# A change to a kernel

A Trainium2 kernel in raw Bass. Each change is traced through the code before it is run; then its result is given, and at the end why.

## The inputs

From the reference program:

~~~python
kernel_name = 'mk_adaln_attn_ffn_d1_seqx_r4_448bc6'
~~~

The reference program's inputs, by name, type and shape:

~~~text
x: float32 [32, 64, 1024]
itok_B_3_7: int32 [32]
itok_B_6_15: int32 [32]
L0_cond_weight: float32 [8, 1024, 1024]
L0_attn_w_qkv: float32 [3072, 1024]
L0_attn_q_ln_w: float32 [1024]
L0_attn_q_ln_b: float32 [1024]
L0_attn_k_ln_w: float32 [1024]
L0_attn_k_ln_b: float32 [1024]
L0_attn_w_out: float32 [1024, 1024]
L0_cond2_base_weight: float32 [1024, 1024]
L0_cond2_base_bias: float32 [1024]
L0_cond2_lora_A_w: float32 [32, 16, 1024]
L0_cond2_lora_B_w: float32 [32, 1024, 16]
L0_ffn_W: float32 [1024, 1024]
L0_ffn_b: float32 [1024]
L0_ffn_A: float32 [64, 1024]
L0_ffn_B: float32 [1024, 64]
L0_ffn_gate_w: float32 [4, 1024]
L0_ffn_gate_b: float32 [4]
~~~

## The kernel

This version passes the check below. Parts that the changes do not touch are left out, as marked.

~~~python
from contextlib import ExitStack
from functools import partial
import numpy as np
import concourse.bass as bass
from concourse import mybir
ALU = mybir.AluOpType
ACT = mybir.ActivationFunctionType
AX_X = mybir.AxisListType.X
F32 = mybir.dt.float32
F32R = mybir.dt.float32r
I32 = mybir.dt.int32
P = 128
MASKED = -3.0e38
CLIP = 8.0
LN_EPS = 1e-5
QUARTERS = 4
RAW_SLOTS = 6
Q, K, V, O, G, F = range(6)
def adaln_attention_ffn(nc, x, ids_expert, ids_lora, w_cond, w_qkv, q_w, q_b, k_w, k_b, w_out,
                        w_base, b_base, lora_a, lora_b, w_ffn, b_ffn, ffn_a, ffn_b, gate_w, gate_b, out):
    B, S, D = x.shape
    E = w_cond.shape[0]
    KC = D // P
    NT = B * S // P
    PAIRS = NT // 2
    HEADS = 32
    DH = D // HEADS
    QO = D // QUARTERS
    OB = QO // P
    HC = KC // 2
    PASSES = 2 * QUARTERS
    STEPS = PASSES * NT
    PACK = 8
    RANK = lora_a.shape[1]
    N_LORA = lora_a.shape[0]
    MAXR = ffn_a.shape[0]
    NG = gate_w.shape[0]
    AG = MAXR + NG
    R2 = 2 * RANK
    FCH = (D + AG) // 3
    FW = D + AG
    LT = B * RANK // P
    GT = KC + LT
    ADAPTER_TILES = {2 + 2 * a: a for a in range(LT)}
    COLUMN_TILES = {t: n for n, t in enumerate(t for t in range(GT) if t not in ADAPTER_TILES)}
    assert S * 2 == P and FCH * 3 == D + AG and 4 * R2 == P and 2 * MAXR == P and NG == 4
    assert OB == 2 and E * OB == NT and KC == 2 * HC
    assert D % 512 == 0 and NT % 2 == 0 and HEADS * S == 2048
    SCALE = float(DH) ** -0.5
    SLOPES = [float(np.float32(1.0) / np.float32(2.0) ** np.float32((h + 1) * 8.0 / HEADS)) for h in range(HEADS)]
# ... lines 51 to 53 left out
    wq_rows = w_qkv[0:D, :].rearrange("(o p) (h i) -> o h p i", p=P, h=2)
    x_halves = x.rearrange("b s d -> (b s) d").rearrange("(t p) (h i) -> t h p i", p=P, h=2)
    w_rows = {Q: w_qkv[0:D, :], K: w_qkv[D:2 * D, :], V: w_qkv[2 * D:3 * D, :], O: w_out, G: w_ffn}
    base_cols = w_base.rearrange("(k p) (i n) -> i p k n", p=P, n=P)
    lora_b_rows = lora_b.rearrange("n (o p) r -> n p o r", p=P)
    ffn_b_rows = ffn_b.rearrange("(o p) r -> p o r", p=P)
    def dram(name, chunked):
        return nc.dram_tensor(name, (NT, P, KC, P) if chunked else (NT, P, D), F32).ap()
    xT_d = dram("xT_d", True)
    cT_d = dram("cT_d", True)
    tr_d = {Q: dram("qT_d", True), K: dram("kT_d", True), V: dram("attT_d", True),
            O: dram("x1T_d", True)}
    g_d = nc.dram_tensor("g_d", (NT, R2, 2, FW), F32).ap()
    b_d = nc.dram_tensor("b_d", (FW,), F32).ap()
    act_src = {Q: cT_d, K: cT_d, V: cT_d, O: tr_d[V], F: tr_d[O]}
    with ExitStack() as ctx:
        def sb(name, shape, dt=F32, scope=ctx):
            return scope.enter_context(nc.sbuf_tensor(name, shape, dt))
        def sem(name):
            return ctx.enter_context(nc.semaphore(name))
        def sem2(name):
            return [sem(f"{name}{u}") for u in range(2)]
# ... lines 76 to 86 left out
        cond = ExitStack()
        wc = [sb(f"wc{h}", [P, E, HC, 2, QO], F32R, cond) for h in range(2)]
        x_st = sb("x_st", [P, 3, HC, 2, 2, S], F32R, cond)
        over_w = sb("over_w", [P, 2 * KC * (D + FW) + HEADS * S - 4 * E * HC * QO - 3 * HC * 2 * P], F32, cond)
        x_in = sb("x_in", [P, 3, HC, P], F32, cond)
        over_act = sb("over_act", [P, 5 * D - 3 * HC * P], F32, cond)
        x_tr = sb("x_tr", [P, 3, HC, P], F32, cond)
        c_part = sb("c_part", [P, NT, QO], F32, cond)
        wc_raw = sb("wc_raw", [P, RAW_SLOTS, HC, P], F32, cond)
        c_sum = sb("c_sum", [P, 2, QO], F32, cond)
        cT_sb = sb("cT_sb", [P, 2, OB, P], F32, cond)
# ... lines 98 to 151 left out
        def bank(name):
            return ctx.enter_context(nc.psum_tensor(name, [P, 512], F32))
# ... lines 154 to 158 left out
        ids_in, ident_ready, cols_in, cols_scaled, consts_ready = (
            sem(n) for n in ("ids_in", "ident_ready", "cols_in", "cols_scaled", "consts_ready"))
        x_loaded, xT_stored, xT_loaded = ([sem(f"{n}{r}") for r in range(3)] for n in ("x_loaded", "xT_stored", "xT_loaded"))
        x_turned = sem("x_turned")
        x_copied = sem2("x_copied")
        wc_loaded = [sem(f"wc_loaded{r}") for r in range(RAW_SLOTS)]
        wc_turned, wc_hi_ready, wc_lo_ready = (sem(n) for n in ("wc_turned", "wc_hi_ready", "wc_lo_ready"))
        xs_hi_ready, xs_lo_ready, cpair_done, c_low_ready, c_summed = (
            sem(n) for n in ("xs_hi_ready", "xs_lo_ready", "cpair_done", "c_low_ready", "c_summed"))
        c_ready, c_turned, cT_ready, cT_stored = (sem2(n) for n in ("c_ready", "c_turned", "cT_ready", "cT_stored"))
        w_loaded = sem("w_loaded")
# ... lines 170 to 195 left out
        def start(eng, counters):
            for counter in counters:
                eng.sem_inc(counter, 1)
        def over_steps(main, tail):
            for i in range(STEPS):
                main(i)
                if i >= 2 and place(i - 2)[1]:
                    tail(i - 2)
        def place(i):
            n, t = divmod(i, NT)
            return n // 2, n % 2, t, t % 2
        def c_tiles(i):
            q, _, t, _ = place(i)
            return PAIRS * q + t // 2
        def wc_blocks(i):
            n, t = divmod(i, NT)
            if t >= NT - 2:
                return ()
            first = NT * (n + 1) + (2 * t if t < 2 else t + 2)
            return (first, first + 1) if t < 2 else (first,)
        def wc_bank(g):
            return (xps[0], xps[1], wps[1])[g % 3]
        def wc_place(g):
            n, b = divmod(g, NT)
            if n == PASSES:
                o, h = divmod(b, 2)
                return tuple(w[:, HC * h:HC * (h + 1), o * P:(o + 1) * P] for w in (w0_hi, w0_lo))
            e, ob = divmod(b, OB)
            return tuple(wc[n % 2][:, e, :, a, ob * P:(ob + 1) * P] for a in range(2))
        def over_phases(eng, before, main, prep, tail, mid):
            for p in (Q, K, V, O):
                def pair(j):
                    main(p, 2 * j + 1, j, 1)
                    prep(p, j + 1)
                    tail(p, 2 * j, j, 0)
                    mid(p, 2 * j + 1, j, 1)
                    main(p, 2 * j + 2, j + 1, 0)
                    tail(p, 2 * j + 1, j, 1)
                    mid(p, 2 * j + 2, j + 1, 0)
                before(p)
                main(p, 0, 0, 0)
                prep(p, 0)
                if p != Q:
                    tail(p - 1, NT - 1, PAIRS - 1, 1)
                mid(p, 0, 0, 0)
                with eng.Fori(0, PAIRS - 2) as j:
                    pair(j)
                pair(PAIRS - 2)
                main(p, NT - 1, PAIRS - 1, 1)
                if p == O:
                    prep(p, KC)
                tail(p, NT - 2, PAIRS - 1, 0)
                mid(p, NT - 1, PAIRS - 1, 1)
        def over_combine(eng, main, tail):
            for t in range(GT):
                main(t, t // 2, t % 2)
                if t == 0:
                    tail(O, NT - 1, PAIRS - 1, 1)
        def over_last(eng, main, tail):
            def pair(j):
                main(2 * j + 1, j, 1)
                tail(2 * j, j, 0)
                main(2 * j + 2, j + 1, 0)
                tail(2 * j + 1, j, 1)
            main(0, 0, 0)
            with eng.Fori(0, PAIRS - 2) as j:
                pair(j)
            pair(PAIRS - 2)
            main(NT - 1, PAIRS - 1, 1)
            tail(NT - 2, PAIRS - 1, 0)
            tail(NT - 1, PAIRS - 1, 1)
        def uses(p, i):
            return PAIRS * min(p, G) + (GT // 2 if p == F else 0) + i
        def tiles_before(p):
            return NT * min(p, G) + (GT if p == F else 0)
        def acts_in(p, i, u):
            last = GT if p == F else 2 * i + u if p == G else -1
            adapters = sum(t % 2 == u and t <= last for t in ADAPTER_TILES)
            return 16 * (uses(p, i) + 1 + (P // RANK - 1) * adapters)
        def blocks(p, b):
            return KC * (p - 1) + b
        def nothing(*_):
            pass
        def loads(p, b):
            if p < O:
                return KC * (p - 1) + b + 1
            return KC * (p - 1) + 4 * (b + 1) if p == O else KC * (p + 2) + b + 1
        block = ctx.enter_context(nc.Block())
        @block.sync
        def _(sp):
            start(sp, from_one_sp)
            sp.dma_start(ids_sb[0:1, 0:B], ids_expert.rearrange("(a n) -> a n", a=1)).then_inc(ids_in, 16)
            sp.dma_start(ids_sb[0:1, B:2 * B], ids_lora.rearrange("(a n) -> a n", a=1)).then_inc(ids_in, 16)
            with nc.allow_non_contiguous_dma(reason="layer norm weights by column"):
                for n, col in enumerate((q_w, q_b, k_w, k_b)):
                    sp.dma_start(ln_cols[:, n, :], col.rearrange("(k p) -> p k", p=P)).then_inc(cols_in, 16)
            def load_block(g):
                if g >= NT * (PASSES + 1):
                    return
                n, b = divmod(g, NT)
                if g >= RAW_SLOTS:
                    sp.wait_ge(wc_turned, g - RAW_SLOTS + 1)
                rows = wq_rows[b // 2, b % 2, :, :] if n == PASSES else wc_rows[n // 2, n % 2, b // OB, b % OB, :, :]
                sp.dma_start(wc_raw[:, g % RAW_SLOTS, :, :].rearrange("p k n -> p (k n)"), rows).then_inc(wc_loaded[g % RAW_SLOTS], 16)
            def load_x(i):
                if i >= 3:
                    sp.wait_ge(x_turned, i - 2)
                _, h, t, _ = place(i)
                sp.dma_start(x_in[:, i % 3, :, :].rearrange("p k n -> p (k n)"), x_halves[t, h, :, :]).then_inc(x_loaded[i % 3], 16)
            def store_xT(i):
                _, h, t, u = place(i)
                sp.wait_ge(x_copied[u], i // 2 + 1)
                sp.dma_start(xT_d[t, :, HC * h:HC * (h + 1), :], x_tr[:, i % 3, :, :]).then_inc(xT_stored[i % 3], 16)
            def load_xT(i):
                if i < 2 * NT + 3:
                    for r in range(3):
                        sp.wait_ge(xT_stored[r], 16 * ((i - 1 - r) // 3 if i - 3 < 2 * NT else 0))
                sp.wait_ge(xs_lo_ready, i - 2)
                _, h, t, _ = place(i)
                sp.dma_start(x_tr[:, i % 3, :, :], xT_d[t, :, HC * h:HC * (h + 1), :]).then_inc(xT_loaded[i % 3], 16)
            def store_c(i):
                q, _, t, u = place(i)
                sp.wait_ge(cT_ready[u], c_tiles(i) + 2)
                sp.dma_start(cT_d[t, :, OB * q:OB * q + OB, :], cT_sb[:, u, :, :]).then_inc(cT_stored[u], 16)
            def step(i):
                if i >= 3 and place(i - 3)[1]:
                    store_c(i - 3)
                if i + 4 < 2 * NT:
                    load_x(i + 4)
                if i + 2 < 2 * NT:
                    store_xT(i + 2)
                if 2 * NT <= i + 5 < STEPS:
                    load_xT(i + 5)
                for g in wc_blocks(i):
                    load_block(g + RAW_SLOTS)
                if i == STEPS - NT:
                    load_w(K, 0)
                if i == STEPS - 8:
                    for w in range(2):
                        load_act(Q, w, 0, w)
            def load_w(p, b):
                if not (p == K and isinstance(b, int) and b == 0):
                    sp.wait_ge(w_turned[1], blocks(p, b))
                if isinstance(b, int) and b == KC:
                    sp.dma_start(w_raw[0:MAXR, :], ffn_a).then_inc(w_loaded, 16)
                    sp.dma_start(w_raw[MAXR:AG, :], gate_w).then_inc(w_loaded, 16)
                elif p == O:
                    for g in range(4):
                        src = w_out.rearrange("n (c g d) -> n g c d", g=4, d=DH)[bass.ds(b * P, P), g, :, :]
                        sp.dma_start(w_raw[:, g * KC * DH:(g + 1) * KC * DH].rearrange("p (c d) -> p c d", d=DH), src).then_inc(w_loaded, 16)
                else:
                    sp.dma_start(w_raw[:, :], w_rows[p][bass.ds(b * P, P), :]).then_inc(w_loaded, 16)
            def load_act(p, t, i, u):
                sp.wait_ge(act_lo_ready[u], uses(p, i))
                if p == F and not (isinstance(t, int) and t < 2):
                    sp.wait_ge(u_done, t - 1)
                if p == Q and isinstance(t, int) and t < 2:
                    sp.wait_ge(x_turned, 2 * NT)
                    sp.wait_ge(cT_stored[u], 16 * (PAIRS * (QUARTERS - 1) + 1) + 1)
                if p == O:
                    sp.wait_ge(tr_stored[u], 16 * (uses(V, i) + 1) + 1)
                if p == F:
                    sp.wait_ge(tr_stored[u], 16 * (uses(O, i) + 1) + 1)
                if p == G:
                    if t in COLUMN_TILES:
                        sp.dma_start(act_raw[:, u, :, :], base_cols[COLUMN_TILES[t], :, :, :]).then_inc(act_loaded[u], 16)
                        return
                    for n in range(P // RANK):
                        adapter = sp.value_load(ids_sb[0:1, bass.ds(B + P // RANK * ADAPTER_TILES[t] + n, 1)], min_val=0, max_val=N_LORA - 1)
                        sp.dma_start(act_raw[:, u, :, n * RANK:(n + 1) * RANK],
                                     lora_b_rows[bass.ds(adapter, 1), :, :, :].rearrange("a p o r -> p (a o) r")).then_inc(act_loaded[u], 16)
                    return
                sp.dma_start(act_raw[:, u, :, :].rearrange("p k n -> p (k n)"),
                             act_src[p][bass.ds(t, 1), :, :, :].rearrange("a p k n -> p (a k n)")).then_inc(act_loaded[u], 16)
            def load_lora_a(t):
                adapters = [sp.value_load(ids_sb[0:1, bass.ds(B + 2 * t + s, 1)], min_val=0, max_val=N_LORA - 1) for s in range(2)]
                if not (isinstance(t, int) and t == 0):
                    sp.wait_ge(la_turned, t)
                for s, n in enumerate(adapters):
                    sp.dma_start(la_raw[s * RANK:(s + 1) * RANK, :],
                                 lora_a[bass.ds(n, 1), :, :].rearrange("a r i -> (a r) i")).then_inc(la_loaded[s], 16)
            def load_lora_rows(t, i, u):
                if isinstance(t, int) and t < 2:
                    sp.wait_ge(g_stored, 16 * LT)
                    if t == 1:
                        sp.wait_ge(acc_done[2][1], GT // 2)
                else:
                    sp.wait_ge(acc_done[2][u], GT // 2 + i)
                for n in range(4):
                    sp.dma_start(gl_st[n * R2:(n + 1) * R2, 1 - u, :].bitcast(F32),
                                 g_d[bass.ds(t, 1), :, n % 2, :].rearrange("a r n -> (a r) n")).then_inc(gl_loaded[u], 16)
            def load_base_block(b):
                sp.wait_ge(w_turned[1], blocks(G, KC) + 1)
                if b:
                    sp.wait_ge(bias_step, 3 * b - 2)
                if b == KC:
                    sp.dma_start(w_raw[0:MAXR, :], ffn_a).then_inc(wb_loaded, 16)
                    sp.dma_start(w_raw[MAXR:AG, :], gate_w).then_inc(wb_loaded, 16)
                else:
                    sp.dma_start(w_raw[:, :], w_ffn[b * P:(b + 1) * P, :]).then_inc(wb_loaded, 16)
            def store_bias():
                sp.wait_ge(bias_col_ready, 2)
                with nc.allow_non_contiguous_dma(reason="a bias column to a row"):
                    sp.dma_start(b_d[AG:FW].rearrange("(k p) -> p k", p=P), bias_col[:, 0:KC]).then_inc(bias_stored, 16)
                    sp.dma_start(b_d[0:AG].rearrange("(p k) -> p k", k=1), bias_col[0:AG, KC:KC + 1]).then_inc(bias_stored, 16)
            def spread_bias():
                sp.wait_ge(bias_stored, 32)
                for w in range(2):
                    sp.wait_ge(tr_stored[w], 16 * uses(O, PAIRS) + 1)
                sp.dma_start(bias_row[:, :], b_d.partition_broadcast(P)).then_inc(bias_row_in, 16)
                for w in range(2):
                    sp.dma_start(ffn_b_nat[:, :, w * MAXR:(w + 1) * MAXR], ffn_b_rows).then_inc(fb_loaded[w], 16)
            def load_qk(t, i, u):
                if not (isinstance(t, int) and t == 0):
                    sp.wait_ge(scores_done, 4 * t)
                sp.wait_ge(tr_stored[u], 16 * (uses(K, i) + 1) + 1)
                for n, (src, loaded) in enumerate(((tr_d[Q], q_loaded), (tr_d[K], k_loaded))):
                    sp.dma_start(aux[:, n, :], src[bass.ds(t, 1), :, :, :].rearrange("a p k n -> p (a k n)")).then_inc(loaded, 16)
            def main(p, t, i, u):
                if not (isinstance(t, int) and t >= NT - 2):
                    load_act(p, t + 2, i + 1, u)
                else:
                    load_act(p + 1, u, 0, u)
                if p == V:
                    if isinstance(t, int) and t == 0:
                        for w in range(2):
                            sp.wait_ge(tr_stored[w], 16 * uses(K, 0) + 1)
                    load_qk(t, i, u)
                if p == O:
                    if isinstance(t, int) and t == 0:
                        sp.wait_ge(scores_done, 4 * NT)
                    sp.wait_ge(acc_free[1], NT * O + t)
                    sp.dma_start(aux[:, u, :], x_rows[bass.ds(t, 1), :, :].rearrange("a p d -> p (a d)")).then_inc(res_loaded[u], 16)
            def main_combine(t, i, u):
                if t + 2 < GT:
                    load_act(G, t + 2, i + 1, u)
                else:
                    load_act(F, u, 0, u)
                if t == 0:
                    for w in range(2):
                        sp.wait_ge(turned[w], uses(V, PAIRS) + 1)
                    sp.dma_start(bb_row[:, :], b_base.partition_broadcast(P)).then_inc(bb_in, 16)
                    sp.wait_ge(bias_cleared, 2)
                    with nc.allow_non_contiguous_dma(reason="biases by column"):
                        sp.dma_start(bias_add[:, 0:KC], b_ffn.rearrange("(k p) -> p k", p=P)).then_inc(bias_add_in, 16)
                        sp.dma_start(bias_add[MAXR:AG, KC:KC + 1], gate_b.rearrange("(p k) -> p k", k=1)).then_inc(bias_add_in, 16)
                if t <= KC:
                    load_base_block(t)
                if t == KC + 1:
                    store_bias()
                if t - 1 in ADAPTER_TILES:
                    store_lora(t - 1)
                if t == GT - 2:
                    spread_bias()
                    load_lora_a(0)
                    load_lora_rows(0, 0, 0)
            def store_lora(t):
                for c in range(3):
                    sp.wait_ge(acc_free[c], (NT * G if c < 2 else 0) + t + 2)
                n = ADAPTER_TILES[t]
                sp.dma_start(g_d[4 * n:4 * n + 4, :, :, :].rearrange("t r a n -> (t r) a n"),
                             g_out[:, :, :].bitcast(F32)).then_inc(g_stored, 16)
            def main_last(t, i, u):
                if not (isinstance(t, int) and t == NT - 1):
                    load_lora_a(t + 1)
                    load_lora_rows(t + 1, i + u, 1 - u)
                if not (isinstance(t, int) and t >= NT - 2):
                    load_act(F, t + 2, i + 1, u)
            def prep(p, b):
                if not (isinstance(b, int) and b >= KC - 1):
                    load_w(p + 1, b + 1)
                elif p == O:
                    if b == KC - 1:
                        load_w(G, KC)
                else:
                    load_w(p + 2, 0)
            def tail(p, t, i, u):
                sp.wait_ge(tr_ready[u], uses(p, i) + 2)
                sp.dma_start(tr_d[p][bass.ds(t, 1), :, :, :].rearrange("a p k n -> p (a k n)"),
                               tr_sb[:, 1 if p == V else u, :, :].rearrange("p k n -> p (k n)")).then_inc(tr_stored[u], 16)
            def tail_last(t, i, u):
                sp.wait_ge(acc_free[2], GT + t + 2)
                sp.dma_start(out_rows[bass.ds(t, 1), :, :].rearrange("a p d -> p (a d)"), nat[:, u, :]).then_inc(out_stored[u], 16)
            for g in range(RAW_SLOTS):
                load_block(g)
                if g % 2:
                    load_x(g // 2)
            for g in range(RAW_SLOTS, NT + RAW_SLOTS):
                load_block(g)
            for i in range(2):
                store_xT(i)
            load_x(3)
            over_steps(step, nothing)
            for i in range(STEPS - 3, STEPS):
                store_c(i)
            for u in range(2):
                sp.wait_ge(cT_stored[u], 16 * QUARTERS * PAIRS + 1)
            over_phases(sp, nothing, main, prep, tail, nothing)
            over_combine(sp, main_combine, tail)
            over_last(sp, main_last, tail_last)
            for u in range(2):
                sp.wait_ge(out_stored[u], 16 * PAIRS + 1)
                sp.wait_ge(tr_stored[u], 16 * PAIRS * 4 + 1)
            for r in range(3):
                sp.wait_ge(xT_stored[r], 16 * len(range(r, 2 * NT, 3)))
        @block.tensor
        def _(pe):
            start(pe, from_one_pe)
            pe.wait_ge(ident_ready, 2)
            pe.wait_ge(ids_in, 32)
            def turn_x(i):
                u = i % 2
                pe.wait_ge(x_loaded[i % 3], 16 * (i // 3 + 1))
                if i >= 2:
                    pe.wait_ge(xs_lo_ready, i - 1)
                    pe.wait_ge(x_copied[u], i // 2)
                for k in range(HC):
                    last = nc.tensor.transpose(xps[2 + u][:, k * P:(k + 1) * P], x_in[:, i % 3, k, :], ident[:, :])
                last.then_inc(x_turned, 1)
            def turn_block(g):
                pe.wait_ge(wc_loaded[g % RAW_SLOTS], 16 * (g // RAW_SLOTS + 1))
                if g >= 3:
                    pe.wait_ge(wc_lo_ready, g - 2)
                for k in range(HC):
                    last = nc.tensor.transpose(wc_bank(g)[:, k * P:(k + 1) * P], wc_raw[:, g % RAW_SLOTS, k, :], ident[:, :])
                last.then_inc(wc_turned, 1)
            def turn_c(i):
                u = i % 2
                pe.wait_ge(c_ready[u], c_tiles(i) + 1)
                pe.wait_ge(cT_ready[u], c_tiles(i) + 1)
                pe.wait_ge(cT_ready[1 - u], c_tiles(i) + u + 1)
                for ob in range(OB):
                    last = nc.tensor.transpose(wps[0][:, u * QO + ob * P:u * QO + (ob + 1) * P], c_sum[:, u, ob * P:(ob + 1) * P], ident[:, :])
                last.then_inc(c_turned[u], 1)
            def expert_products(i, s, packed):
                _, h, t, u = place(i)
                e = packed // E ** ((2 * t + s) % PACK) % E
                if s == 0 and i >= 2:
                    pe.wait_ge(c_summed, 2 * i - 2)
                for k in range(HC):
                    for a in range(2):
                        last = nc.tensor.matmul(acc[u][:, s * QO:(s + 1) * QO], x_st[:, i % 3, k, s, :, :].rearrange("p a n -> p (a n)"),
                                                wc[h][:, bass.ds(e, 1), k, a, :].rearrange("p e n -> p (e n)"),
                                                start=(k == 0 and a == 0), stop=(k == HC - 1 and a == 1))
                if s:
                    last.then_inc(cpair_done, 1)
            def step(i):
                nonlocal packed
                if i + 2 < 2 * NT:
                    turn_x(i + 2)
                if 2 * i % PACK == 0:
                    pe.reg_mov(word, packs[2 * i % B // PACK])
                    packed = pe.snap(word, min_val=0, max_val=E ** PACK - 1)
                if i % NT == 0:
                    pe.wait_ge(wc_lo_ready, i + NT)
                pe.wait_ge(xs_hi_ready, i + 1)
                pe.wait_ge(xs_lo_ready, i + 1)
                late = wc_blocks(i)
                for s in range(2):
                    expert_products(i, s, packed)
                    if s < len(late):
                        turn_block(late[s])
            packed = None
# ... lines 559 to 561 left out
            for g in range(NT):
                turn_block(g)
                if g in (NT // 2, NT // 2 + 2):
                    turn_x((g - NT // 2) // 2)
            over_steps(step, turn_c)
            pe.wait_ge(wc_lo_ready, NT * (PASSES + 1))
            pe.wait_ge(c_summed, 2 * STEPS)
            def turn_w(p, b):
                rows = AG if isinstance(b, int) and b == KC else P
# ... lines 571 to 579 left out
            def lora_a_in(t):
                for s in range(2):
                    pe.wait_ge(la_loaded[s], 16 * t + 16)
                if not (isinstance(t, int) and t == 0):
                    pe.wait_ge(la_ready, t)
                else:
                    pe.wait_ge(tr_ready[0], uses(O, PAIRS) + 1)
            def turn_a(t):
                for k in range(KC):
                    last = nc.tensor.transpose(xps[0][:, k * R2:(k + 1) * R2], la_raw[:, k * P:(k + 1) * P], ident[0:R2, 0:R2])
                last.then_inc(la_turned, 1)
            def lora_u(t, u):
                pe.wait_ge(la_ready, t + 1)
                if not (isinstance(t, int) and t == 0):
                    pe.wait_ge(u_masked, t)
                for k in range(KC):
                    last = nc.tensor.matmul(xps[1][0:R2, 0:P], la_T[:, k, :], act_raw[:, u, k, :],
                                            start=(k == 0), stop=(k == KC - 1))
                last.then_inc(u_done, 1)
            def before(p):
                if p == Q:
                    return
                for h in range(2):
                    pe.wait_ge(w_lo_ready[h], blocks(p + 1, 1 if p == G else 0))
            def turn_ffn_b():
                for w in range(2):
                    pe.wait_ge(fb_loaded[w], 16)
                    pe.wait_ge(tr_ready[w], uses(O, PAIRS) + 1)
                for r in range(2):
                    for o in range(4):
                        last = nc.tensor.transpose(xps[2 + r][:, o * P:(o + 1) * P], ffn_b_nat[:, 4 * r + o, :], ident[:, :])
                last.then_inc(fb_turned, 1)
            def before_last():
                pe.wait_ge(act_loaded[0], acts_in(F, 0, 0))
                lora_u(0, 0)
# ... lines 615 to 636 left out
            def turn_probs(t, g):
                pe.wait_ge(probs_ready, 4 * t + g + 1)
                pe.wait_ge(pT_ready[g % 2], 2 * t + g // 2 + 1)
                for n in range(4):
                    h = 8 * g + 2 * n
                    last = nc.tensor.transpose(xps[g % 2][:, n * P:(n + 1) * P],
                                               scores[:, h:h + 2, :].rearrange("p h k -> p (h k)"), ident[:, :])
                last.then_inc(pT_done, 1)
            def turn_early(t, step):
                if step == 5:
                    turn_probs(t, 0)
                    turn_probs(t, 1)
            def products(p, u, c, dst, cols, close, between=nothing):
                done = 0
                for k in range(KC):
# ... lines 652 to 658 left out
            def main(p, t, i, u):
# ... lines 660 to 668 left out
                for c in range(2):
                    pe.wait_ge(acc_free[c], NT * p + t + 1)
                    if p == Q and isinstance(t, int) and t == 0 and c == 1:
                        turn_c(STEPS - 2)
                        turn_c(STEPS - 1)
                    between = partial(turn_early, late[0]) if late and c else nothing
                    products(p, u, c, acc[c][:, :], slice(c * 512, (c + 1) * 512), True, between).then_inc(acc_done[c][u], 1)
            def main_combine(t, i, u):
# ... lines 677 to 728 left out
            def prep(p, b):
                if p == Q and isinstance(b, int) and b == 0:
                    for w in range(2):
                        pe.wait_ge(cT_ready[w], QUARTERS * PAIRS + 1)
                turn_w(p + 1, b)
            def tail(p, t, i, u):
# ... lines 735 to 760 left out
                last.then_inc(turned[u], 1)
            over_phases(pe, before, main, prep, tail, nothing)
            before(G)
            over_combine(pe, main_combine, tail)
            before_last()
            over_last(pe, main_last, nothing)
        @block.scalar
        def _(act):
            start(act, from_one_act)
            act.wait_ge(consts_ready, 1)
            def copy_c(i):
                u = i % 2
                act.wait_ge(c_turned[u], c_tiles(i) + 2)
                act.wait_ge(cT_stored[u], 16 * c_tiles(i) + 1)
                nc.scalar.activation(cT_sb[:, u, :, :].rearrange("p o n -> p (o n)"), wps[0][:, u * QO:(u + 1) * QO], ACT.Copy).then_inc(cT_ready[u], 1)
            def block_hi(g):
                n, b = divmod(g, NT)
                act.wait_ge(wc_turned, g + 1)
                if n >= 2 and b == 0:
                    act.wait_ge(cpair_done, NT * (n - 1))
                nc.scalar.activation(wc_place(g)[0], wc_bank(g)[:, :].rearrange("p (k n) -> p k n", k=HC), ACT.Copy).then_inc(wc_hi_ready, 1)
            def x_hi(i):
                u = i % 2
                if i < 2 * NT:
                    act.wait_ge(x_turned, i + 1)
                    src = xps[2 + u][:, :].rearrange("p (k s n) -> p k s n", s=2, n=S)
                else:
                    act.wait_ge(xT_loaded[i % 3], 16 * len(range(2 * NT + (i - 2 * NT) % 3, i + 1, 3)))
                    src = x_tr[:, i % 3, :, :].rearrange("p k (s n) -> p k s n", s=2)
                if i >= 3:
                    act.wait_ge(cpair_done, i - 2)
                nc.scalar.activation(x_st[:, i % 3, :, :, 0, :], src, ACT.Copy).then_inc(xs_hi_ready, 1)
                if i < 2 * NT and u == 0:
                    if i >= 3:
                        act.wait_ge(xT_stored[i % 3], 16 * (i // 3))
                    nc.scalar.activation(x_tr[:, i % 3, :, :].rearrange("p k n -> p (k n)"), xps[2][:, :], ACT.Copy).then_inc(x_copied[0], 1)
            def low_half(i):
                u = i % 2
                act.wait_ge(cpair_done, i + 1)
                if i >= 1:
                    act.wait_ge(c_summed, 2 * i)
                nc.scalar.activation(c_low[:, :], acc[u][S:P, :], ACT.Copy).then_inc(c_low_ready, 1)
            def step(i):
                if i + 2 < STEPS:
                    x_hi(i + 2)
                late = wc_blocks(i)
                for g in late[:1]:
                    block_hi(g)
                low_half(i)
                for g in late[1:]:
                    block_hi(g)
                if i == STEPS - 3:
                    split_act(Q, 0, 0, 0)
            def split_w(p, b):
# ... lines 815 to 824 left out
            def split_act(p, t, i, u):
                act.wait_ge(act_loaded[u], acts_in(p, i, u))
                c = 2 if p == F or p == G and not (isinstance(i, int) and i == 0) else 1
                act.wait_ge(acc_done[c][u], uses(p, i) - (uses(G, 0) if c == 2 else 0))
                nc.scalar.activation(act_hi[:, u, :, :], act_raw[:, u, :, :], ACT.Copy).then_inc(act_hi_ready[u], 1)
            def copy_a(t):
                act.wait_ge(la_turned, t + 1)
                if not (isinstance(t, int) and t == 0):
                    act.wait_ge(u_done, t)
                nc.scalar.activation(la_T[:, :, :].rearrange("p k r -> p (k r)"), xps[0][:, 0:KC * R2], ACT.Copy).then_inc(la_ready, 1)
            def copy_probs(t, i, u, g):
                act.wait_ge(pT_done, 4 * t + g + 1)
                if g >= 2:
                    act.wait_ge(pT_used[g % 2], (2 * t if g % 2 == 0 else t) + 2)
                elif g == 0:
                    act.wait_ge(pT_used[0], 2 * t + 1)
                elif not (isinstance(t, int) and t == 0):
                    act.wait_ge(turned[1 - u], uses(V, i + u) + 1)
                nc.scalar.activation(pT_sb[:, g % 2, :, :].rearrange("p a n -> p (a n)"), xps[g % 2][:, :], ACT.Copy).then_inc(pT_ready[g % 2], 1)
            def exponentials(t, groups):
                for g in groups:
                    act.wait_ge(shifted, 4 * t + g + 1)
                    part = scores[:, 8 * g:8 * g + 8, :]
                    nc.scalar.activation(part, part, ACT.Exp).then_inc(exp_ready, 1)
# ... lines 849 to 885 left out
            def before_last():
                act.wait_ge(fb_turned, 1)
                for r in range(2):
                    nc.scalar.activation(fb_hi[:, 0, r * 512:(r + 1) * 512], xps[2 + r][:, :], ACT.Copy).then_inc(fb_hi_ready, 1)
            def main_last(t, i, u):
                if not (isinstance(t, int) and t == NT - 1):
                    split_act(F, t + 1, i + u, 1 - u)
                    copy_a(t + 1)
                act.wait_ge(gate_step, 6 * t + 2)
                nc.scalar.activation(gate[:, 2, :], gate[:, 1, :], ACT.Exp).then_inc(gate_exp, 1)
                act.wait_ge(aT_done, t + 1)
                act.wait_ge(acc_free[2], GT + t + 1)
                nc.scalar.activation(aT_st[:, :], wps[1][:, 0:P], ACT.Copy).then_inc(aT_ready, 1)
            def prep(p, b):
                split_w(p + 1, b)
# ... lines 901 to 935 left out
            for g in range(NT):
                block_hi(g)
                if g in (NT // 2, NT // 2 + 2):
                    x_hi((g - NT // 2) // 2)
            over_steps(step, copy_c)
            for i in range(STEPS - 2, STEPS):
                copy_c(i)
            over_phases(act, nothing, main, prep, tail, mid)
            over_combine(act, main_combine, tail)
            before_last()
            over_last(act, main_last, nothing)
        @block.vector
        def _(dve):
# ... lines 949 to 957 left out
            def block_lo(g):
                dve.wait_ge(wc_hi_ready, g + 1)
                hi, lo = wc_place(g)
                nc.vector.tensor_tensor(lo, wc_bank(g)[:, :].rearrange("p (k n) -> p k n", k=HC), hi.bitcast(F32), ALU.subtract).then_inc(wc_lo_ready, 1)
            def x_lo(i):
                u = i % 2
# ... lines 964 to 968 left out
                else:
                    src = x_tr[:, i % 3, :, :].rearrange("p k (s n) -> p k s n", s=2)
                nc.vector.tensor_tensor(x_st[:, i % 3, :, :, 1, :], src, x_st[:, i % 3, :, :, 0, :].bitcast(F32), ALU.subtract).then_inc(xs_lo_ready, 1)
                if i < 2 * NT and u == 1:
                    if i >= 3:
                        dve.wait_ge(xT_stored[i % 3], 16 * (i // 3))
                    nc.vector.tensor_copy(x_tr[:, i % 3, :, :].rearrange("p k n -> p (k n)"), xps[3][:, :]).then_inc(x_copied[1], 1)
            def add_halves(i, s):
                q, h, t, u = place(i)
                dve.wait_ge(c_low_ready, i + 1)
                if h:
# ... lines 980 to 986 left out
            def first_act_lo():
                dve.wait_ge(act_hi_ready[0], 1)
                nc.vector.tensor_tensor(act_lo[:, 0, :, :], act_raw[:, 0, :, :], act_hi[:, 0, :, :].bitcast(F32), ALU.subtract).then_inc(act_lo_ready[0], 1)
            def step(i):
                if i + 2 < STEPS:
                    x_lo(i + 2)
                late = wc_blocks(i)
                for g in late[:1]:
                    block_lo(g)
                for s in range(2):
                    add_halves(i, s)
                for g in late[1:]:
                    block_lo(g)
                if i == STEPS - 2:
                    first_act_lo()
            for g in range(NT):
                block_lo(g)
                if g in (NT // 2, NT // 2 + 2):
                    x_lo((g - NT // 2) // 2)
            over_steps(step, nothing)
            for w in range(2):
                dve.wait_ge(c_ready[w], QUARTERS * PAIRS)
            def split_w(p, b):
                last_block = isinstance(b, int) and b == KC
                n, off = (AG, 0) if last_block else (P, AG if p == G else 0)
                for h in range(2):
                    dve.wait_ge(w_hi_ready[h], blocks(p, b) + 1)
                    cols = slice(0, AG) if last_block else bass.ds(off + b * P, P)
                    nc.vector.tensor_tensor(w_lo[p][:, 4 * h:4 * h + 4, cols],
                                            wps[h][:, :].rearrange("p (k n) -> p k n", k=4)[:, :, 0:n],
                                            w_hi[p][:, 4 * h:4 * h + 4, cols].bitcast(F32), ALU.subtract).then_inc(w_lo_ready[h], 1)
            def clip_v(t, i, u, c):
                if not (isinstance(t, int) and t == 0):
                    dve.wait_ge(v_spread, t)
                else:
                    dve.wait_ge(tr_stored[0], 16 * uses(V, 0) + 1)
                dve.wait_ge(acc_done[c][u], uses(V, i) + 1)
                nc.vector.tensor_scalar(v_nat[:, c * 512:(c + 1) * 512], acc[c][:, :], CLIP, -CLIP, ALU.min, ALU.max).then_inc(acc_free[c], 1)
            def bias_max(t, g):
                n, part = 4 * t + g, scores[:, 8 * g:8 * g + 8, :]
                dve.wait_ge(scores_done, n + 1)
                nc.vector.tensor_tensor(part, xps[g][:, :].rearrange("p (h k) -> p h k", k=S), alibi[:, 8 * g:8 * g + 8, :], ALU.add).then_inc(scores_biased, 1)
                dve.wait_ge(scores_biased, n + 2)
                nc.vector.tensor_reduce(smax[:, 8 * g:8 * g + 8], part, AX_X, ALU.max).then_inc(max_ready, 1)
            def normalize(t, g):
                n, part = 4 * t + g, scores[:, 8 * g:8 * g + 8, :]
                dve.wait_ge(exp_ready, n + 1)
                nc.vector.tensor_reduce(ssum[:, 8 * g:8 * g + 8], part, AX_X, ALU.add).then_inc(sum_ready, 1)
                dve.wait_ge(sum_ready, n + 1)
                nc.vector.reciprocal(smax[:, 8 * g:8 * g + 8], ssum[:, 8 * g:8 * g + 8]).then_inc(rsum_ready, 1)
                dve.wait_ge(rsum_ready, n + 1)
                nc.vector.tensor_tensor(part, part, smax[:, 8 * g:8 * g + 8].unsqueeze(2).to_broadcast([P, 8, S]), ALU.mult).then_inc(probs_ready, 1)
# ... lines 1039 to 1053 left out
            def main(p, t, i, u):
# ... lines 1055 to 1078 left out
                if p == O and isinstance(t, int) and t == 0:
                    softmax(NT - 1, nothing)
                if p == O:
                    dve.wait_ge(turned[u], uses(p, i) + 1)
# ... lines 1083 to 1089 left out
            def base_bias(b):
                n = AG if b == KC else P
                dve.wait_ge(wb_loaded, 16 * (b + 1) + (16 if b == KC else 0))
                nc.vector.tensor_tensor(nat[0:n, 0, :], w_raw[0:n, :], bb_row[0:n, :], ALU.mult).then_inc(bias_step, 1)
                dve.wait_ge(bias_step, 3 * b + 1)
                nc.vector.tensor_reduce(bias_part[0:n, :], nat[0:n, 0, :].rearrange("p (k n) -> p k n", k=KC), AX_X, ALU.add).then_inc(bias_step, 1)
                dve.wait_ge(bias_step, 3 * b + 2)
                nc.vector.tensor_reduce(bias_col[0:n, b:b + 1], bias_part[0:n, :], AX_X, ALU.add).then_inc(bias_step, 1)
# ... lines 1098 to 1122 left out
            def before_last():
                for r in range(2):
                    dve.wait_ge(fb_hi_ready, 2)
                    nc.vector.tensor_tensor(fb_lo[:, 0, r * 512:(r + 1) * 512], xps[2 + r][:, :],
                                            fb_hi[:, 0, r * 512:(r + 1) * 512].bitcast(F32), ALU.subtract).then_inc(fb_lo_ready, 1)
                dve.wait_ge(bias_row_in, 16)
                split_u(0, 0, 0)
# ... lines 1130 to 1136 left out
                nc.vector.tensor_copy(u_st[R2:2 * R2, :], u_seq[:, :]).then_inc(u_step, 1)
                dve.wait_ge(u_step, 3 * t + 2)
                nc.vector.tensor_tensor(u_st[2 * R2:3 * R2, :], u_seq[:, :], u_st[0:R2, :].bitcast(F32), ALU.subtract).then_inc(u_step, 1)
                nc.vector.tensor_tensor(u_st[3 * R2:4 * R2, :], u_seq[:, :], u_st[0:R2, :].bitcast(F32), ALU.subtract).then_inc(u_ready, 1)
            def main_last(t, i, u):
                gates(t)
                dve.wait_ge(out_stored[u], 16 * i + 1)
                for c in range(3):
                    dve.wait_ge(acc_done[c][u], (uses(F, 0) if c < 2 else GT // 2) + i + 1)
                    first = AG if c == 0 else 0
                    nc.vector.tensor_tensor(nat[:, u, c * FCH + first - AG:(c + 1) * FCH - AG], acc3[c][:, first:FCH],
                                            bias_row[:, c * FCH + first:(c + 1) * FCH], ALU.add).then_inc(acc_free[c], 1)
                if not (isinstance(t, int) and t == NT - 1):
                    split_u(t + 1, i + u, 1 - u)
            def gates(t):
                n = 6 * t
                dve.wait_ge(ag_done, t + 1)
                nc.vector.tensor_tensor(ag[:, :], acc[0][:, 0:AG], bias_row[:, 0:AG], ALU.add).then_inc(ag_ready, 1)
                dve.wait_ge(ag_ready, t + 1)
                nc.vector.tensor_reduce(gate[:, 0, 0:1], ag[:, MAXR:AG], AX_X, ALU.max).then_inc(gate_step, 1)
                dve.wait_ge(gate_step, n + 1)
                nc.vector.tensor_scalar(gate[:, 1, :], ag[:, MAXR:AG], gate[:, 0, 0:1], None, ALU.subtract).then_inc(gate_step, 1)
                dve.wait_ge(gate_exp, t + 1)
                nc.vector.tensor_scalar(gate[:, 3, :], gate[:, 2, :], 1.0, None, ALU.is_lt).then_inc(gate_step, 1)
                dve.wait_ge(gate_step, n + 3)
                nc.vector.tensor_tensor(gate[:, 4, 0:1], gate[:, 3, 0:1], gate[:, 3, 1:2], ALU.mult).then_inc(gate_step, 1)
                dve.wait_ge(gate_step, n + 4)
                nc.vector.tensor_tensor(gate[:, 5, 0:1], gate[:, 4, 0:1], gate[:, 3, 2:3], ALU.mult).then_inc(gate_step, 1)
                dve.wait_ge(gate_step, n + 5)
                nc.vector.tensor_copy(a_msk[:, 0:8], ag[:, 0:8])
                nc.vector.tensor_scalar(a_msk[:, 8:16], ag[:, 8:16], gate[:, 3, 0:1], None, ALU.mult)
                nc.vector.tensor_scalar(a_msk[:, 16:32], ag[:, 16:32], gate[:, 4, 0:1], None, ALU.mult)
                nc.vector.tensor_scalar(a_msk[:, 32:64], ag[:, 32:64], gate[:, 5, 0:1], None, ALU.mult).then_inc(gate_step, 1)
                dve.wait_ge(gate_step, n + 6)
                dve.wait_ge(aT_done, t)
                nc.vector.tensor_copy(a_parts[:, 0, :].bitcast(F32R), a_msk[:, :]).then_inc(a_ready, 1)
                dve.wait_ge(a_ready, 2 * t + 1)
                nc.vector.tensor_tensor(a_parts[:, 1, :].bitcast(F32R), a_msk[:, :], a_parts[:, 0, :], ALU.subtract).then_inc(a_ready, 1)
            def prep(p, b):
                split_w(p + 1, b)
            over_phases(dve, nothing, main, prep, nothing, nothing)
            dve.wait_ge(mask_ready, 3)
            over_combine(dve, main_combine, nothing)
            before_last()
            over_last(dve, main_last, nothing)
        @block.gpsimd
        def _(pool):
            nc.gpsimd.memset(ident[:, :], 0.0).then_inc(ident_ready, 1)
            nc.gpsimd.memset(eps_col[:, :], LN_EPS).then_inc(consts_ready, 1)
            pool.wait_ge(ident_ready, 1)
            nc.gpsimd.affine_select(out=ident[:, :], in_=ident[:, :], compare_op=ALU.not_equal, fill=1.0, base=0,
                                    pattern=[[-1, P]], channel_multiplier=1).then_inc(ident_ready, 1)
            nc.gpsimd.memset(seq_mask[:, :], 1.0).then_inc(mask_ready, 1)
            pool.wait_ge(mask_ready, 1)
            nc.gpsimd.affine_select(out=seq_mask[:, :].rearrange("r (s n) -> r s n", s=2), in_=seq_mask[:, :].rearrange("r (s n) -> r s n", s=2),
                                    compare_op=ALU.is_ge, fill=0.0, base=0, pattern=[[-RANK, 2], [0, S]], channel_multiplier=1).then_inc(mask_ready, 1)
            pool.wait_ge(mask_ready, 2)
            nc.gpsimd.affine_select(out=seq_mask[:, :].rearrange("r (s n) -> r s n", s=2), in_=seq_mask[:, :].rearrange("r (s n) -> r s n", s=2),
                                    compare_op=ALU.is_ge, fill=0.0, base=RANK - 1, pattern=[[RANK, 2], [0, S]], channel_multiplier=-1).then_inc(mask_ready, 1)
            def add_parts(i):
                q, h, t, u = place(i)
                if not h:
                    return
                pool.wait_ge(c_summed, 2 * i + 2)
                nc.gpsimd.tensor_tensor(c_sum[:, u, :], c_sum[:, u, :], c_part[:, t, :], ALU.add).then_inc(c_ready[u], 1)
            over_steps(add_parts, nothing)
            def split_act(p, i, u):
                pool.wait_ge(act_hi_ready[u], uses(p, i) + 1)
                nc.gpsimd.tensor_tensor(act_lo[:, u, :, :], act_raw[:, u, :, :], act_hi[:, u, :, :].bitcast(F32), ALU.subtract).then_inc(act_lo_ready[u], 1)
            def build_alibi(part):
                if part == 0:
                    nc.gpsimd.memset(v_bd[:, :, :, :], 0.0).then_inc(alibi_step, 1)
                    for s in range(2):
                        pool.wait_ge(alibi_step, s + 1)
                        nc.gpsimd.iota(rel[s * S:(s + 1) * S, :], pattern=[[1, S]], base=0, channel_multiplier=-1,
                                       allow_small_or_imprecise_dtypes=True).then_inc(alibi_step, 1)
                    pool.wait_ge(alibi_step, 3)
                elif part < 3:
                    pool.wait_ge(alibi_step, 3)
                    for n in range((part - 1) * HEADS // 2, part * HEADS // 2):
                        nc.gpsimd.tensor_scalar(alibi[:, n, :], rel[:, :], SLOPES[4 * (n % 8) + n // 8], None, ALU.mult).then_inc(alibi_step, 1)
                else:
                    s = part - 3
                    pool.wait_ge(alibi_step, HEADS + 3 + s)
                    rows = alibi[s * S:(s + 1) * S, :, :]
                    nc.gpsimd.affine_select(out=rows, in_=rows, compare_op=ALU.is_ge, fill=MASKED, base=0,
                                            pattern=[[0, HEADS], [-1, S]], channel_multiplier=1).then_inc(alibi_step, 1)
                    pool.wait_ge(alibi_step, HEADS + 4 + s)
            def shift(t):
                for g in range(4):
                    part = scores[:, 8 * g:8 * g + 8, :]
                    pool.wait_ge(max_ready, 4 * t + g + 1)
                    nc.gpsimd.tensor_tensor(part, part, smax[:, 8 * g:8 * g + 8].unsqueeze(2).to_broadcast([P, 8, S]), ALU.subtract).then_inc(shifted, 1)
            def main(p, t, i, u):
                if p == V and not (isinstance(t, int) and t == 0):
                    shift(t - 1)
                if p == O and isinstance(t, int) and t == 0:
                    shift(NT - 1)
                if not (isinstance(t, int) and t == NT - 1):
                    split_act(p, i + u, 1 - u)
                else:
                    split_act(p + 1, 0, 0)
                if p == Q and isinstance(t, int) and t == NT - 1:
                    build_alibi(0)
                if p == K and isinstance(t, int):
                    if t >= NT - 2:
                        pool.wait_ge(act_lo_ready[1 - u], uses(K, PAIRS - 1) + 1 if t == NT - 2 else uses(V, 0) + 1)
                    build_alibi({0: 1, NT - 3: 2, NT - 2: 3, NT - 1: 4}[t])
            def main_combine(t, i, u):
                if t + 1 < GT:
                    split_act(G, i + u, 1 - u)
                else:
                    split_act(F, 0, 0)
            def main_last(t, i, u):
                if not (isinstance(t, int) and t == NT - 1):
                    split_act(F, i + u, 1 - u)
            pool.wait_ge(xs_lo_ready, STEPS)
            over_phases(pool, nothing, main, nothing, nothing, nothing)
            over_combine(pool, main_combine, nothing)
            over_last(pool, main_last, nothing)
_INS = ["x", "itok_B_3_7", "itok_B_6_15", "L0_cond_weight", "L0_attn_w_qkv", "L0_attn_q_ln_w", "L0_attn_q_ln_b",
        "L0_attn_k_ln_w", "L0_attn_k_ln_b", "L0_attn_w_out", "L0_cond2_base_weight", "L0_cond2_base_bias",
        "L0_cond2_lora_A_w", "L0_cond2_lora_B_w", "L0_ffn_W", "L0_ffn_b", "L0_ffn_A", "L0_ffn_B",
        "L0_ffn_gate_w", "L0_ffn_gate_b"]
def kernel(**inputs):
    import numpy as _np
    import concourse.bacc as _bacc
    from concourse import mybir as _mybir
    from concourse.bass_utils import run_bass_kernel_spmd as _run
    nc = _bacc.Bacc("TRN2", target_bir_lowering=False, num_devices=1)
    arrays, args = {}, []
    for name in _INS:
        a = _np.ascontiguousarray(inputs[name])
        arrays[f"in_{name}"] = a
        args.append(nc.dram_tensor(f"in_{name}", a.shape, _mybir.dt.from_np(a.dtype), kind="ExternalInput").ap())
    args.append(nc.dram_tensor("out_0", inputs["x"].shape, _mybir.dt.float32, kind="ExternalOutput").ap())
# ... lines 1273 to 1276 left out
~~~

## The check

Each version is built for the chip and then run in the instruction-level simulator with its race detector on. The run must end, and the outputs must be finite and agree with the reference within bounds. A version can fail by a data race, a semaphore race, a deadlock, NaN or inf, wrong values, a read of memory that it has not written, or a refusal by the build. The simulator fills memory that was never written with NaN and refuses most reads of bytes that still belong to an earlier tile. The race detector takes semaphore waits and drains, with what follows from them, as order. Queue order serves between TensorE's matmuls and transposes, except in the row-tile case below; on another engine it does not order a compute instruction's write after an earlier compute instruction's read, whatever the distance. It also counts as data races, when nothing orders them, two engines on one PSUM bank and 32-partition quadrant, reads included; two matmuls from different row tiles of one tiling mode into one bank and quadrant; and two Pool instructions in which different Q7 cores both read or both write the same 16 partitions, the cores being counted from each operand's start partition. A wait on an engine's compute instruction covers its earlier compute instructions. Most reads of SBUF or PSUM bytes last written under another tensor's name are refused, padding included.

## Change 1, to the kernel above

~~~diff
--- before.py
+++ after.py
@@ -297,22 +297,10 @@
                     sp.wait_ge(wc_turned, g - RAW_SLOTS + 1)
                 rows = wq_rows[b // 2, b % 2, :, :] if n == PASSES else wc_rows[n // 2, n % 2, b // OB, b % OB, :, :]
                 sp.dma_start(wc_raw[:, g % RAW_SLOTS, :, :].rearrange("p k n -> p (k n)"), rows).then_inc(wc_loaded[g % RAW_SLOTS], 16)
-            def load_x(i):
-                if i >= 3:
-                    sp.wait_ge(x_turned, i - 2)
-                _, h, t, _ = place(i)
-                sp.dma_start(x_in[:, i % 3, :, :].rearrange("p k n -> p (k n)"), x_halves[t, h, :, :]).then_inc(x_loaded[i % 3], 16)
             def store_xT(i):
                 _, h, t, u = place(i)
                 sp.wait_ge(x_copied[u], i // 2 + 1)
                 sp.dma_start(xT_d[t, :, HC * h:HC * (h + 1), :], x_tr[:, i % 3, :, :]).then_inc(xT_stored[i % 3], 16)
-            def load_xT(i):
-                if i < 2 * NT + 3:
-                    for r in range(3):
-                        sp.wait_ge(xT_stored[r], 16 * ((i - 1 - r) // 3 if i - 3 < 2 * NT else 0))
-                sp.wait_ge(xs_lo_ready, i - 2)
-                _, h, t, _ = place(i)
-                sp.dma_start(x_tr[:, i % 3, :, :], xT_d[t, :, HC * h:HC * (h + 1), :]).then_inc(xT_loaded[i % 3], 16)
             def store_c(i):
                 q, _, t, u = place(i)
                 sp.wait_ge(cT_ready[u], c_tiles(i) + 2)
@@ -320,12 +308,8 @@
             def step(i):
                 if i >= 3 and place(i - 3)[1]:
                     store_c(i - 3)
-                if i + 4 < 2 * NT:
-                    load_x(i + 4)
                 if i + 2 < 2 * NT:
                     store_xT(i + 2)
-                if 2 * NT <= i + 5 < STEPS:
-                    load_xT(i + 5)
                 for g in wc_blocks(i):
                     load_block(g + RAW_SLOTS)
                 if i == STEPS - NT:
@@ -478,13 +462,10 @@
                 sp.dma_start(out_rows[bass.ds(t, 1), :, :].rearrange("a p d -> p (a d)"), nat[:, u, :]).then_inc(out_stored[u], 16)
             for g in range(RAW_SLOTS):
                 load_block(g)
-                if g % 2:
-                    load_x(g // 2)
             for g in range(RAW_SLOTS, NT + RAW_SLOTS):
                 load_block(g)
             for i in range(2):
                 store_xT(i)
-            load_x(3)
             over_steps(step, nothing)
             for i in range(STEPS - 3, STEPS):
                 store_c(i)
@@ -1199,7 +1180,27 @@
                     return
                 pool.wait_ge(c_summed, 2 * i + 2)
                 nc.gpsimd.tensor_tensor(c_sum[:, u, :], c_sum[:, u, :], c_part[:, t, :], ALU.add).then_inc(c_ready[u], 1)
-            over_steps(add_parts, nothing)
+            def load_x(i):
+                if i >= 3:
+                    pool.wait_ge(x_turned, i - 2)
+                _, h, t, _ = place(i)
+                pool.dma_start(x_in[:, i % 3, :, :].rearrange("p k n -> p (k n)"), x_halves[t, h, :, :]).then_inc(x_loaded[i % 3], 16)
+            def load_xT(i):
+                if i < 2 * NT + 3:
+                    for r in range(3):
+                        pool.wait_ge(xT_stored[r], 16 * len(range(r, i - 2, 3)))
+                pool.wait_ge(xs_lo_ready, i - 2)
+                _, h, t, _ = place(i)
+                pool.dma_start(x_tr[:, i % 3, :, :], xT_d[t, :, HC * h:HC * (h + 1), :]).then_inc(xT_loaded[i % 3], 16)
+            def step(i):
+                if i + 4 < 2 * NT:
+                    load_x(i + 4)
+                if 2 * NT <= i + 5 < STEPS:
+                    load_xT(i + 5)
+                add_parts(i)
+            for i in range(4):
+                load_x(i)
+            over_steps(step, nothing)
             def split_act(p, i, u):
                 pool.wait_ge(act_hi_ready[u], uses(p, i) + 1)
                 nc.gpsimd.tensor_tensor(act_lo[:, u, :, :], act_raw[:, u, :, :], act_hi[:, u, :, :].bitcast(F32), ALU.subtract).then_inc(act_lo_ready[u], 1)
~~~

### Trace

1. Hunks in order.
- Hunk 1: `load_x` and `load_xT` leave the SP block, with their waits on `x_turned`, `xT_stored` and `xs_lo_ready`.
- Hunk 2: SP `step` loses both calls. It keeps `store_c`, `store_xT`, `load_block`, `load_w(K, 0)` and `load_act(Q, ...)`.
- Hunk 3: the SP prologue loses `load_x(0..3)`.
- Hunk 4: Pool gains both helpers. Its wait count becomes `16 * len(range(r, i - 2, 3))`. Pool runs `load_x(0..3)`, then per step the loads and afterwards `add_parts(i)`.
- Buffers touched: `x_in`, `x_tr`, DRAM `xT_d`. Semaphores: `x_loaded`, `xT_loaded`, `xT_stored`, `x_turned`, `xs_lo_ready`. No shape or allocation changes.

2. Legality of DMAs from Pool. The transfers are F32 DRAM to F32 SBUF, with no PSUM, transpose or cast. `x_in[:, i % 3, :, :]` is 128 rows of 4*128 floats. `x_tr` has the same size against `xT_d[t, :, HC*h:HC*(h+1), :]`. The Trainium skill's DMA page lets GpSimd issue plain copies, 16 increments each. At most three loads per buffer are outstanding, since each reuse waits. This is legal.

3. Sizes for the trips. D = 1024 follows from OB = 2 with QUARTERS = 4, so KC = 8 and HC = 4. NT = 2E. E = 8 keeps `over_w` positive (35904 - 32768 - 3072 = 64), so take NT = 16, 2NT = 32, STEPS = 128. The index arguments hold for another even NT too.

4. Is `x_in` overwritten while PE reads it? Trip 3: `load_x(3)` waits `x_turned >= 1`, so `turn_x(0)` has read slot 0. Trip 16 waits for 14, which covers `turn_x(13)`, slot 1. Trip 31 waits for 29, which covers `turn_x(28)`, slot 1. PE waited on `x_loaded[i % 3]` before each turn, so two increments of one `x_loaded` semaphore never overlap in flight. Closed by `pool.wait_ge(x_turned, i - 2)`.

5. Why did the count change, and is it right? The old value for i = 32 was r=0: 10, r=1: 10, r=2: 9, meaning stores through 28. Slot 2 was last stored by tile 29, whose store the old wait did not include; that store came earlier on the same SP queue. The DMA page says an earlier descriptor has finished reading when a later one completes within one queue. With two issuing queues that relation is gone, so store 29 must be in the count. New value: `len(range(0,30,3))` = 10, `range(1,30,3)` = 10, `range(2,30,3)` = 10, the last being 2..29. At i = 33 the values are 11, 10, 10, which includes store 30. At i = 34 they are 11, 11, 10, every store through 31. These totals equal the SP epilogue's totals, so each is reachable. Slot reuse against the store's read is ordered.

6. Could a wait on `xT_stored[r]` be met by a mixture of two stores? Store 30 can be in flight while Pool waits for ten on r = 0. But tile 30 is copied by `x_hi(30)` only after `act.wait_ge(xT_stored[i % 3], 16 * (i // 3))`, that is 160, so store 27 has fully landed. For odd tiles the DVE copy has the same printed wait. Increments of one semaphore are therefore serial across stores, and the threshold names one set of them.

7. `x_tr` after the changeover. `load_xT(35)` skips the store waits and waits `xs_lo_ready >= 33`, so `x_lo(32)` is done. `x_lo(32)` subtracts what `x_hi(32)` wrote; the head of `x_lo` is partly left out and its wait is not guessed. `x_hi(32)` itself is ordered with Pool if that dependency is waited for, and its lines are unchanged. `load_xT(127)` waits for 125, covering `x_lo(124)`, same slot 1. For i = 32..34 the old slot content came from copies; `store_xT` waits `x_copied`, so store completion covers the copy too.

8. DRAM read after write. `load_xT(32)` reads the half of t = 0, h = 0 written by store 0. `load_xT(47)` reads store 15, and `load_xT(63)` reads store 31. Pool held the completion counts of all stores at i = 34, so later reads are ordered after them. Closed by the three-semaphore loop on Pool.

9. Which waits did SP lose for its other DMAs? `load_w(K, 0)` at step 112 has no wait of its own. Where `w_raw` lies is in left-out lines. If it shared bytes with the dead `x_in`, SP has still waited `wc_turned` for blocks turned during late PE steps, far after `turn_x(31)`. A wait on an engine's compute instruction covers its earlier compute instructions, and PE waited `x_loaded`. Shared bytes with live `x_tr` would clash with loads through 127 whatever queue issues them. `load_act(Q, ...)` at step 120 waits `x_turned, 2 * NT` explicitly, and `cT_stored`. Later SP DMAs follow the full `cT_stored` totals, which follow `turn_c(127)` on PE, hence all x products. The lost waits leave no access open in the printed lines.

10. Pool's own later writes. `split_act` writes `act_lo`, which may lie over `x_tr`. `pool.wait_ge(xs_lo_ready, STEPS)` still precedes it, and x_lo(127) follows the arrival of load 127.

11. Deadlock by `add_parts` now sitting between loads? At Pool step i, `load_x(i+4)` needs `turn_x(i+1)`, which PE does at step i-1. That PE step needs x tiles i-1 and i+1 (loaded in Pool steps at or before i-3) and `c_summed` of earlier steps. PE's `turn_c(i-3)` after its step i-1 needs `c_ready` from Pool step i-3. All are earlier.

12. The tighter case is `load_xT(i+5)` before `add_parts(i)`. At i = 27: it waits store 29 and `xs_lo_ready >= 30`. Store 29 is in SP step 27 and needs `x_copied[1] >= 15` from `x_lo(29)`, the start of DVE step 27. DVE step 27 follows `add_halves(26)`, partly left out; any need for Pool's finished sums at 24 or even 25 is met, as Pool has passed `add_parts(26)`'s predecessors. Should Pool still be in `add_parts(26)`, that needs only `c_summed >= 54`, from DVE step 26. SP step 27 follows `store_c(24)`, whose chain needs Pool step 24. At i = 122, `load_xT(127)` needs `x_lo(124)`, whose input was loaded in Pool step 119. No cycle appears.

13. Prologue. SP now goes through `load_block(0..21)` with waits on PE turns, then `store_xT(0)`. PE turns x tile 0 at g = 8, loaded by Pool meanwhile. `load_x(3)` waits `x_turned >= 1`. `ident_ready` is raised by Pool before this wait, so PE is not held. SP no longer issues the x loads, and nothing circles back.

14. Pool neighbours. `add_parts` touches `c_sum` and `c_part`, and the new DMAs touch neither. Its `c_summed` wait is kept. Each moved semaphore has a single issuing queue. Name scope: `place`, `x_halves`, `xT_d` and `HC` are outer names, and no SP call to the removed helpers remains.

15. Weighing. The riskiest new access is Pool's `load_xT(32..34)` writing `x_tr` slots that SP stores may still read. `pool.wait_ge(xT_stored[r], 16 * len(range(r, i - 2, 3)))` closes it with exact, reachable counts. Left-out overlay and `add_halves` lines leave a small remainder. The forecast is a pass.

Verdict before the run: it passes the check (chance of passing: 90 in 100).

### Result

The version passed the check. It also gave the right result on a Trainium2 chip.

## Why change 1 passed

A near version failed with a data race:

~~~text
RaceCondition: Single-core race (core 0)
WRITE(x_tr) without proper synchronization with prior op WRITE(x_tr) which is DVE instruction #153, but this WRITE is only synchronized with DVE instructions through #152. The current op is SDMA packets on SWDGE queue 0 (qPoolDynamic) engines 0,1,2,3,4,5,6,7,8,9,10,11,12,13,14,15 (#32 on engine 0).
Prior Instruction I-25716 : DVE TensorCopy wait:S[xT_stored2]>=144 out=[dt.float32@x_tr_set+1024:[[1536, 128], [1, 512]]] in=[dt.float32@xps3_set:[[512, 128], [1, 512]]]  update:S[x_copied1]++1
[cut]
~~~

From that version to this one:

~~~diff
--- before.py
+++ after.py
@@ -1189,5 +1189,5 @@
                 if i < 2 * NT + 3:
                     for r in range(3):
-                        pool.wait_ge(xT_stored[r], 16 * ((i - 1 - r) // 3 if i - 3 < 2 * NT else 0))
+                        pool.wait_ge(xT_stored[r], 16 * len(range(r, i - 2, 3)))
                 pool.wait_ge(xs_lo_ready, i - 2)
                 _, h, t, _ = place(i)
~~~

The weak place is the changeover from stored tiles to reloaded ones. `load_xT(32)` overwrites slot 2 of `x_tr`, last filled by the DVE copy of tile 29 and read by store 29.

On SP, `store_xT(29)` came first with its `x_copied[u]` wait, and the store and the load shared a queue. Pool has neither. Its `xs_lo_ready, i - 2` wait gives 30, which reaches only the subtract of `x_lo(29)`; the `tensor_copy` into `x_tr` is the next DVE instruction.

The near version asked for `(i - 1 - r) // 3` stores: at i = 32, r = 2 that is 9, so store 29 is missing. Its message fits: `I-25716` waits `S[xT_stored2]>=144`, which is 16 * 9 and so tile 29. It writes offset 1024, slot 2, as DVE #153, while Pool is synchronized through #152 only.

The new `16 * len(range(r, i - 2, 3))` gives 10 there. Store 29 must have finished, and it had waited for the copy, so the earlier write and the store's read are both ordered. The deciding rule, from the message and the code, is that a wait on an engine's compute instruction covers its compute instructions up to the one waited on and not the next.

The trace in hindsight. Step 5 decided it: it recounts the old threshold at 32 and the new one at 32, 33 and 34, and finds store 29 missing from the old one. It frames the danger as the store's read; the message names the DVE copy's write, which step 7 covers with "so store completion covers the copy too". Steps 7 and 12 leaned on the left-out parts of `x_lo` and `add_halves`, and step 9 on the left-out place of `w_raw`. The pass settles those doubts for the simulator, and the correct chip result agrees.

To carry over. When a DMA moves to another engine's queue, recount each wait threshold for the slot it overwrites, and include the last store and the copy that filled the slot, since the old queue's earlier waits and order no longer apply.
